# First full version: two spectral convolution layers with group norms fused into one forward and one inverse transform, hand-synchronised

A Trainium2 kernel in raw Bass, reviewed for correctness before it was run.

## The reference

~~~python
import numpy as np
import jax
import jax.numpy as jnp
def _softmax(x, axis=-1):
    return jax.nn.softmax(x, axis=axis)
def _gelu(x):
    return jax.nn.gelu(x, approximate=True)
def _silu(x):
    return jax.nn.silu(x)
def _sigmoid(x):
    return jax.nn.sigmoid(x)
def _layernorm(x, axis=-1, eps=1e-5):
    m = jnp.mean(x, axis=axis, keepdims=True)
    v = jnp.var(x, axis=axis, keepdims=True)
    return (x - m) / jnp.sqrt(v + eps)
def _scatter_add(tgt, idx, src, axis=0):
    return tgt.at[idx].add(src)
def _segment_sum(src, seg, n):
    return jax.ops.segment_sum(src, seg, n)
kernel_name = 'mk_conv_preact_d2_conv_nhwc64_e7ce08'
def setup_inputs(seed: int = 0):
    np.random.seed(seed)
    _w = jnp.asarray
    def _rec_inputs():
        import jax
        import jax.numpy as jnp
        _gk = jax.random.key(seed)
        x = -0.000125 + 0.9999 * jax.random.normal(jax.random.fold_in(_gk, 1), (8, 256, 256, 64), jnp.float32)
        return x
    x = _rec_inputs()
    def _L0_conv_setup():
        import jax, jax.numpy as jnp
        import numpy as np
        MODES = 12
        IN_C = 64
        OUT_C = 64
        key = jax.random.key(seed)
        k1, k2, k3 = jax.random.split(key, 3)
        x = jax.random.normal(k1, (8, 256, 256, IN_C), dtype=jnp.float32)
        w_real = jax.random.normal(k2, (IN_C, OUT_C, MODES, MODES), dtype=jnp.float32) * 0.01
        w_imag = jax.random.normal(k3, (IN_C, OUT_C, MODES, MODES), dtype=jnp.float32) * 0.01
        return {'x': x, 'w_real': w_real, 'w_imag': w_imag}
    _L0_conv_all = _L0_conv_setup()
    _L0_conv_in = {k: v for k, v in _L0_conv_all.items() if k in ('w_real', 'w_imag', )}
    del _L0_conv_all
    def _L1_conv_setup():
        import jax, jax.numpy as jnp
        import numpy as np
        M0F, M0B, M1 = (16, 16, 17)
        key = jax.random.key(seed)
        k1, k2, k3 = jax.random.split(key, 3)
        X = jax.random.normal(k1, (16, 128, 128, 64), dtype=jnp.float32)
        kernel_re = jax.random.uniform(k2, (32, 17, 64, 64), dtype=jnp.float32)
        kernel_im = jax.random.uniform(k3, (32, 17, 64, 64), dtype=jnp.float32)
        return {'X': X, 'kernel_re': kernel_re, 'kernel_im': kernel_im}
    _L1_conv_all = _L1_conv_setup()
    _L1_conv_in = {k: v for k, v in _L1_conv_all.items() if k in ('kernel_re', 'kernel_im', )}
    del _L1_conv_all
    return {
        "x": x,
        "L0_conv_w_real": _L0_conv_in["w_real"],
        "L0_conv_w_imag": _L0_conv_in["w_imag"],
        "L1_conv_kernel_re": _L1_conv_in["kernel_re"],
        "L1_conv_kernel_im": _L1_conv_in["kernel_im"],
    }
def reference(x, L0_conv_w_real, L0_conv_w_imag, L1_conv_kernel_re, L1_conv_kernel_im):
    import jax
    import jax.numpy as jnp
    def _L0_conv_ref(x, w_real, w_imag):
        import jax, jax.numpy as jnp
        import numpy as np
        MODES = 12
        IN_C = 64
        OUT_C = 64
        xc = jnp.transpose(x, (0, 3, 1, 2)).astype(jnp.complex64)
        x_ft = jnp.fft.fft2(xc, axes=(-2, -1))
        x_ft = x_ft[:, :, :MODES, :MODES]
        w = w_real + 1j * w_imag
        out_ft = jnp.einsum('bcmn,comn->bomn', x_ft, w)
        B = x.shape[0]
        H, W = (x.shape[1], x.shape[2])
        out_full = jnp.zeros((B, OUT_C, H, W), dtype=jnp.complex64)
        out_full = out_full.at[:, :, :MODES, :MODES].set(out_ft)
        out = jnp.fft.ifft2(out_full, axes=(-2, -1))
        return jnp.transpose(jnp.real(out), (0, 2, 3, 1))
    def _L1_conv_ref(X, kernel_re, kernel_im):
        import jax, jax.numpy as jnp
        import numpy as np
        M0F, M0B, M1 = (16, 16, 17)
        kernel = kernel_re + 1j * kernel_im
        Co = kernel.shape[-2]
        s1, s2 = (X.shape[-3], X.shape[-2])
        Xf = jnp.fft.rfftn(X, axes=(-3, -2), norm='forward')
        Yf = jnp.zeros(Xf.shape[:-1] + (Co,), dtype=Xf.dtype)
        Yf = Yf.at[:, :M0F, :M1].set(jnp.einsum('xyij,bxyj->bxyi', kernel[:M0F, :M1], Xf[:, :M0F, :M1]))
        Yf = Yf.at[:, -M0B:, :M1].set(jnp.einsum('xyij,bxyj->bxyi', kernel[-M0B:, :M1], Xf[:, -M0B:, :M1]))
        return jnp.fft.irfftn(Yf, axes=(-3, -2), s=(s1, s2), norm='forward')
    def _gn(v, G=32, eps=1e-5):
        B_, H_, W_, C_ = v.shape
        g = v.reshape(B_, H_, W_, G, C_ // G)
        m = jnp.mean(g, axis=(1, 2, 4), keepdims=True)
        s = jnp.var(g, axis=(1, 2, 4), keepdims=True)
        return ((g - m) / jnp.sqrt(s + eps)).reshape(v.shape)
    def _ln_c(v, eps=1e-6):
        m = jnp.mean(v, axis=-1, keepdims=True)
        s = jnp.var(v, axis=-1, keepdims=True)
        return (v - m) / jnp.sqrt(s + eps)
    def _ln_t(v, eps=1e-5):
        m = jnp.mean(v, axis=-1, keepdims=True)
        s = jnp.var(v, axis=-1, keepdims=True)
        return (v - m) / jnp.sqrt(s + eps)
    def _to_tokens(v):
        B_, H_, W_, C_ = v.shape
        return v.reshape(B_, H_ * W_, C_)
    def _from_tokens(t, like):
        return t.reshape(like.shape)
    x = x + _L0_conv_ref(_gn(x), L0_conv_w_real, L0_conv_w_imag)
    x = x + _L1_conv_ref(_gn(x), L1_conv_kernel_re, L1_conv_kernel_im)
    return x
_drawn_inputs = setup_inputs
def setup_inputs(seed=0):
    import zlib
    import numpy as np
    out = dict(_drawn_inputs(seed))
    spreads = {}
    factors = {'L0_conv_w_real': 4.281, 'L0_conv_w_imag': 4.268}
    for name, (base, spread) in spreads.items():
        noise = np.random.default_rng([zlib.crc32(name.encode()), seed]).standard_normal(out[name].shape)
        drawn = base * np.exp(spread * noise) if base else spread * noise
        out[name] = jnp.asarray(drawn.astype(out[name].dtype))
    for name, factor in factors.items():
        out[name] = (out[name] * factor).astype(out[name].dtype)
    return out
~~~

## The kernel

A first version; none has passed the check yet.

The kernel's forward pass reads each image once, computes its low-frequency modes with TensorE matmuls against cosine and sine bases, and gathers group-norm sums with `bn_stats`. Both layers are then applied in mode space: layer 0's effect on the spectrum and variance is derived from the modes, so the second group norm needs no second pass. One merged inverse transform then adds both layers to `x` as images stream through the ring again. Five engines run concurrently under explicit semaphores, and one arena is reused phase by phase to fit SBUF.

~~~python
from contextlib import ExitStack
import numpy as np
import concourse.bass as bass
from concourse import mybir
F32 = mybir.dt.float32
ALU = mybir.AluOpType
ACT = mybir.ActivationFunctionType
AX = mybir.AxisListType
B, H, W, C = 8, 256, 256, 64
P = 128
HT = H // P
WF, WH = 2, W // 2
M0 = 12
MR, NR = 17, 17
MX = 2 * (MR - 1)
MODES = MX * NR
NPIX = H * W
G = C // 2
EPS = 1e-5
SLOTS = 8
WS = WH // SLOTS
SLOT = HT * WF * WS * C
WT = 8
TILES = WH // WT
HB = 2 * MR
NE, NO = NR // 2 + 1, NR // 2
CG = 4
GROUPS = C // CG
BANK = 512
CHUNK = 16
CHUNKS = MODES // CHUNK
KG = CHUNK // 4
QG = 8
QGROUPS = -(-HB // QG)
ZGROUPS = C // 4
FT = SLOTS * HT * WF * 2
def columns(names_widths):
    at, out = 0, {}
    for name, width in names_widths:
        out[name] = (at, width)
        at += width
    return out, at
EARLY, EARLY_W = columns([("rows", HT * WF * 2 * HB), ("even", 2 * NE), ("odd", 2 * NO), ("turn", P), ("flip", P),
                          ("flipturn", P), ("minus_j", P), ("place_re", P), ("place_im", P), ("place_conj", P),
                          ("pair", P), ("pair_top", P), ("spread", P), ("ones", 1), ("eps", 1), ("minus_n_top", 1),
                          ("two_top", 1)])
STEPS = ["group_sums", "mean0", "meansq_x", "mean0_sq", "var0", "inv0", "dc0", "staged0", "staged0_dc", "y0_a", "y0_b",
         "seed_n0", "seed", "yh", "yh_dc", "cross", "cross_yh", "add_modes", "add_conj", "quad", "dquad", "mean1",
         "var1_part", "mean1_sq", "var1", "inv1", "inv1n", "dc1"]
AFTER = {name: i + 1 for i, name in enumerate(STEPS)}
LATE, LATE_W = columns([("ident", P), ("rows_back", HT * P), ("cols_back", W)])
def constants():
    early, late = np.zeros((P, EARLY_W)), np.zeros((P, LATE_W))
    def put(t, where, name, value, row=0):
        a, w = where[name]
        value = value.reshape(value.shape[0], -1)
        t[row:row + value.shape[0], a:a + value.shape[1]] = value
    m, n, h = np.arange(MR), np.arange(NR), np.arange(H)
    angle = 2 * np.pi * ((h[:, None] * m[None, :]) % H) / H
    basis = np.stack([np.cos(angle), np.sin(angle)], -1)
    rows = np.zeros((P, HT, WF, 2, MR, 2))
    for ht in range(HT):
        for wf in range(WF):
            for odd in range(2):
                rows[:, ht, wf, odd] = basis[ht * P:(ht + 1) * P] * (-1 if wf and odd else 1)
    put(early, EARLY, "rows", rows)
    put(early, EARLY, "even", basis[:WH, 0::2].transpose(0, 2, 1))
    put(early, EARLY, "odd", basis[:WH, 1::2].transpose(0, 2, 1))
    eye, none = np.eye(C), np.zeros((C, C))
    blocks = {"turn": [[none, -eye], [eye, none]], "flip": [[eye, none], [none, -eye]],
              "flipturn": [[none, eye], [eye, none]], "minus_j": [[none, eye], [-eye, none]]}
    for name, b in blocks.items():
        put(early, EARLY, name, np.block(b).T)
    put(early, EARLY, "place_re", np.hstack([0.5 * eye, none]))
    put(early, EARLY, "place_im", np.hstack([none, 0.5 * eye]))
    put(early, EARLY, "place_conj", np.hstack([none, -0.5 * eye]))
    pair = np.kron(np.eye(G), np.ones((2, 2))) / (2 * NPIX)
    put(early, EARLY, "pair", np.block([[pair, pair], [pair, pair]]))
    put(early, EARLY, "pair_top", np.block([[pair, pair], [none, none]]))
    put(early, EARLY, "spread", np.tile(np.kron(np.eye(G), np.ones((1, 2))), (1, 2)) / (2 * NPIX))
    put(early, EARLY, "ones", np.ones((P, 1)))
    put(early, EARLY, "eps", np.full((P, 1), EPS))
    top = np.repeat([1.0, 0.0], C)[:, None]
    put(early, EARLY, "minus_n_top", -NPIX * top)
    put(early, EARLY, "two_top", 2 * top)
    put(late, LATE, "ident", np.eye(P))
    back = basis.transpose(1, 2, 0).reshape(HB, H)
    put(late, LATE, "rows_back", back)
    put(late, LATE, "rows_back", back, row=C)
    weight = np.where(n == 0, 1.0, 2.0)[:, None]
    put(late, LATE, "cols_back", (basis.transpose(2, 1, 0) * weight).reshape(2 * NR, W))
    return early.astype(np.float32), late.astype(np.float32)
def spectral_layers(nc, x, w_re, w_im, k_re, k_im, early_c, late_c, out):
    ctx = ExitStack()
    with ctx:
        def sb(name, width):
            return ctx.enter_context(nc.sbuf_tensor(name, [P, width], F32))
        def sem(name):
            return ctx.enter_context(nc.semaphore(name))
        ring = sb("ring", SLOTS * SLOT)
        xm = sb("xm", MODES * B)
        arena = sb("arena", MODES * 2 * B + C // 2 * W)
        early = sb("early", EARLY_W)
        late = sb("late", LATE_W)
        small = sb("small", 16 * B)
        banks = ctx.enter_context(nc.psum_tensor("banks", [P, 8, BANK], F32))
        def const(name, rows=P):
            t, where = (early, EARLY) if name in EARLY else (late, LATE)
            a, w = where[name]
            return t[0:rows, a:a + w]
        xs = ring[:, :].rearrange("p (s ht wf w c) -> p s ht wf w c", s=SLOTS, ht=HT, wf=WF, w=WS)
        xpos = ring[:, :].rearrange("p (hf pos g two) -> p hf g pos two", hf=2, g=G, two=2)
        xmv = xm[:, :].rearrange("p (m n b) -> p m n b", n=NR, b=B)
        def part(a, w, rows=P):
            return arena[0:rows, a:a + w], a + w
        rows_f, at = part(0, C * WH, 2 * HB)
        rows_t, at = part(at, 2 * HB * C)
        cols_f, at = part(at, 2 * MR * NR)
        bn, at = part(at, 2 * G * 6)
        sqa, at = part(at, 2 * G * 2)
        sqb, at = part(at, 2 * G * 2)
        sumsq, at = part(at, B * G)
        assert at <= arena.shape[1]
        rows_f = rows_f.rearrange("k (c w) -> k c w", c=C)
        rows_tv = rows_t.rearrange("w (k c) -> w k c", c=C)
        cols_fv = cols_f.rearrange("p (q m n) -> p q m n", q=2, m=MR)
        bnv = bn.rearrange("p (hf g six) -> p hf g six", hf=2, g=G)
        bns = bn.rearrange("p (hg eo three) -> p hg eo three", eo=2, three=3)
        sumsqv = sumsq.rearrange("p (b g) -> p b g", b=B)
        L0 = M0 * M0
        w0, at0 = part(0, C * L0)
        xs0, at0x = part(at0, L0 * 2 * B)
        y0, at1 = part(at0x, L0 * 2 * B, C)
        yh, at1 = part(at1, L0 * B)
        tmp, at1 = part(at1, L0 * B)
        w0v = w0.rearrange("p (o f) -> p o f", f=L0)
        xs0v = xs0.rearrange("p (m n v b) -> p m n v b", m=M0, n=M0, v=2)
        xs0f = xs0.rearrange("p (f v b) -> p f v b", v=2, b=B)
        y0v = y0.rearrange("p (m n vb) -> p m n vb", m=M0, n=M0)
        y0f = y0.rearrange("p (f v b) -> p f v b", v=2, b=B)
        res, atr = part(0, MODES * 2 * B, C)
        assert atr <= at0
        raw, at2 = part(at0, 2 * CHUNK * C)
        assert at2 <= at0x
        raw2, at3 = part(at0x, 2 * CHUNK * C)
        kt, at3 = part(at3, 2 * CHUNK * C)
        assert at3 <= at1
        xst, at3 = part(at1, 2 * CHUNK * 2 * B)
        assert at3 <= arena.shape[1]
        rawv = raw.rearrange("p (k g ri e j) -> p k g ri e j", k=2, g=KG, ri=2, e=2)
        raw2v = raw2.rearrange("p (k g e rj) -> p k g e rj", k=2, g=KG, e=2)
        ktv = kt.rearrange("p (k f i) -> p k f i", k=2, f=CHUNK)
        xstv = xst.rearrange("p (k f v b) -> p k f v b", k=2, f=CHUNK, v=2)
        resv = res.rearrange("p (m n v b) -> p m n v b", n=NR, v=2, b=B)
        resf = res.rearrange("p (f vb) -> p f vb", vb=2 * B)
        tb = early[0:C, 0:HB * 2 * NR].rearrange("o (m r q n) -> o m r q n", m=MR, r=2, q=2)
        tbf = early[0:C, 0:HB * 2 * NR].rearrange("o (k nb) -> o k nb", k=HB)
        qs = xm[0:2 * NR, 0:C // 2 * P].rearrange("nb (o q k) -> nb o q k", q=2, k=C)
        qso = xm[0:2 * NR, 0:C // 2 * P].rearrange("nb (o qk) -> nb o qk", qk=P)
        z, _ = part(atr, C // 2 * W)
        zv = z.rearrange("p (w o) -> p w o", o=C // 2)
        def vec(i, rows=P):
            return small[0:rows, i * B:(i + 1) * B]
        gsum, mean0, mean0_sq, var0, std0, inv0, dc0, quad, dquad = (vec(i) for i in range(9))
        mean1, mean1_sq, var1, std1, inv1, inv1n, meansq_x = (vec(i) for i in range(9, 16))
        consts_loaded = sem("consts_loaded")
        x_loaded = [sem(f"x_loaded{s}") for s in range(SLOTS)]
        rows_done, rows_stored = sem("rows_done"), sem("rows_stored")
        turned, turn_stored = sem("turned"), sem("turn_stored")
        cols_done, cols_stored = sem("cols_done"), sem("cols_stored")
        modes_done, modes_stored = sem("modes_done"), sem("modes_stored")
        stats_done, stat_step, sumsq_done = sem("stats_done"), sem("stat_step"), sem("sumsq_done")
        w0_loaded = sem("w0_loaded")
        pe_mix, act_mix, dve_mix = sem("pe_mix"), sem("act_mix"), sem("dve_mix")
        y0_done, y0_stored = sem("y0_done"), sem("y0_stored")
        res_cleared = sem("res_cleared")
        k_loaded = [sem(f"k_loaded{i}") for i in range(2)]
        regrouped, kt_done, kt_act, kt_dve = sem("regrouped"), sem("kt_done"), sem("kt_act"), sem("kt_dve")
        staged, turned_done, turned_stored = sem("staged"), sem("turned_done"), sem("turned_stored")
        mixed, summed = sem("mixed"), sem("summed")
        qs_cleared, tb_cleared, tb_minus = sem("qs_cleared"), sem("tb_cleared"), sem("tb_minus")
        tb_ready, q_done, q_stored = sem("tb_ready"), sem("q_done"), sem("q_stored")
        z_done, z_stored = sem("z_done"), sem("z_stored")
        field_done, added = sem("field_done"), sem("added")
        stored = [sem(f"stored{s}") for s in range(SLOTS)]
        x_dram = x.rearrange("b (ht p) (wf s w) c -> b s ht p wf (w c)", p=P, wf=WF, s=SLOTS)
        out_dram = out.rearrange("b (ht p) (wf s w) c -> b s ht p wf (w c)", p=P, wf=WF, s=SLOTS)
        k_dram = [k.rearrange("x y i j -> (x y i j)").rearrange("(k g p ej) -> k p g ej", g=KG, p=P, ej=2 * C)
                  for k in (k_re, k_im)]
        block = ctx.enter_context(nc.Block())
        @block.sync
        def _(sp):
            sp.dma_start(early[:, :], early_c).then_inc(consts_loaded, 16)
            sp.dma_start(late[:, :], late_c).then_inc(consts_loaded, 16)
            def load_x(b, s):
                for ht in range(HT):
                    src = x_dram[bass.ds(b, 1), s, ht].rearrange("b p wf n -> p (b wf) n")
                    sp.dma_start(xs[:, s, ht].rearrange("p wf w c -> p wf (w c)"), src).then_inc(x_loaded[s], 16)
            for s in range(SLOTS):
                load_x(0, s)
            with sp.Fori(1, B) as b:
                for s in range(SLOTS):
                    sp.wait_ge(rows_done, (b - 1) * TILES + 2 * s + 2)
                    if s % 4 == 0:
                        sp.wait_ge(stats_done, (b - 1) * 2 + s // 4 + 1)
                    load_x(b, s)
            sp.wait_ge(cols_done, B)
            sp.wait_ge(turned, B * GROUPS)
            sp.dma_start(w0v[0:C], w_re.rearrange("c o m n -> c o (m n)")).then_inc(w0_loaded, 16)
            sp.dma_start(w0v[C:P], w_im.rearrange("c o m n -> c o (m n)")).then_inc(w0_loaded, 16)
            def load_k(k, i):
                for ri in range(2):
                    src = k_dram[ri][k] if isinstance(k, int) else \
                        k_dram[ri][bass.ds(k, 1)].rearrange("k p g ej -> p (k g) ej")
                    sp.dma_start(rawv[:, i, :, ri].rearrange("p g e j -> p g (e j)"), src).then_inc(k_loaded[i], 16)
            sp.wait_ge(y0_done, 5)
            load_k(0, 0)
            load_k(1, 1)
            with sp.Fori(1, CHUNKS // 2) as kk:
                for i in range(2):
                    sp.wait_ge(regrouped, (kk - 1) * 2 + i + 1)
                    load_k(2 * kk + i, i)
            def write_out(b, s, k):
                sp.wait_ge(added, k * FT + (s + 1) * (FT // SLOTS))
                for ht in range(HT):
                    dst = out_dram[bass.ds(b, 1), s, ht].rearrange("b p wf n -> p (b wf) n")
                    sp.dma_start(dst, xs[:, s, ht].rearrange("p wf w c -> p wf (w c)")).then_inc(stored[s], 16)
            def image(k, b, again):
                for s in range(SLOTS):
                    write_out(b, s, k)
                    if again and s >= 2:
                        sp.wait_ge(stored[s - 2], k * 32 + 32)
                        load_x(k, s - 2)
                if again:
                    for s in (SLOTS - 2, SLOTS - 1):
                        sp.wait_ge(stored[s], k * 32 + 32)
                        load_x(k, s)
            image(0, B - 1, True)
            with sp.Fori(1, B - 1) as k:
                image(k, k - 1, True)
            image(B - 1, B - 2, False)
            for s in range(SLOTS):
                sp.wait_ge(stored[s], B * 32)
        @block.tensor
        def _(pe):
            row_basis = const("rows").rearrange("p (ht wf k) -> p ht wf k", ht=HT, wf=WF)
            def row_product(b, t, i):
                ht, wf = i // WF, i % WF
                if i == 0:
                    pe.wait_ge(x_loaded[t // 2], b * 32 + 32)
                    if not (isinstance(b, int) and b == 0 and t < 4):
                        pe.wait_ge(rows_stored, b * TILES + t - 3)
                last = nc.tensor.matmul(banks[0:2 * HB, t % 4], row_basis[:, ht, wf],
                                        xs[:, t // 2, ht, wf, (t % 2) * WT:(t % 2 + 1) * WT, :],
                                        start=(i == 0), stop=(i == HT * WF - 1))
                if i == HT * WF - 1:
                    last.then_inc(rows_done, 1)
            def turn_group(b, g, first):
                if g == 0:
                    pe.wait_ge(rows_stored, b * TILES + TILES)
                if not first:
                    pe.wait_ge(turn_stored, b * GROUPS + g - 1)
                    if g < 2:
                        pe.wait_ge(modes_stored, b * 2)
                elif g >= 2:
                    pe.wait_ge(turn_stored, g - 1)
                for j in range(CG):
                    last = nc.tensor.transpose(banks[:, 4 + g % 2, j * 2 * HB:(j + 1) * 2 * HB],
                                               rows_f[:, g * CG + j, :], const("ident")[0:2 * HB, 0:2 * HB])
                last.then_inc(turned, 1)
            def column_modes(b, first):
                pe.wait_ge(turn_stored, b * GROUPS + GROUPS)
                if not first:
                    pe.wait_ge(cols_stored, b * 2)
                for odd, name, width in ((0, "even", 2 * NE), (1, "odd", 2 * NO)):
                    for m in range(MR):
                        k = (odd * MR + m) * 2 * C
                        last = nc.tensor.matmul(banks[:, 6 + odd, m * width:(m + 1) * width],
                                                rows_t[:, k:k + 2 * C], const(name), start=True, stop=True)
                last.then_inc(cols_done, 1)
            def complex_modes(b):
                pe.wait_ge(cols_stored, b * 2 + 2)
                for minus, mats in ((0, ("ident", "turn")), (1, ("flip", "flipturn"))):
                    for q in range(2):
                        src = cols_fv[:, q, 16:0:-1, :] if minus else cols_fv[:, q, 0:16, :]
                        last = nc.tensor.matmul(banks[:, 4 + minus, 0:MODES // 2], const(mats[q]), src,
                                                start=(q == 0), stop=(q == 1))
                    last.then_inc(modes_done, 1)
            pe.wait_ge(consts_loaded, 32)
            for t in range(TILES):
                for i in range(4):
                    row_product(0, t, i)
            def forward(b, first):
                for t in range(4):
                    for i in range(4):
                        row_product(b, t, i)
                        turn_group(b - 1, t * 4 + i, first)
                for t in range(4, TILES):
                    for i in range(4):
                        row_product(b, t, i)
                    if t == 4:
                        column_modes(b - 1, first)
                    if t == 7:
                        complex_modes(b - 1)
            forward(1, True)
            with pe.Fori(2, B) as b:
                forward(b, False)
            for g in range(GROUPS):
                turn_group(B - 1, g, False)
            column_modes(B - 1, False)
            complex_modes(B - 1)
            pe.wait_ge(sumsq_done, B)
            pe.wait_ge(cols_stored, 2 * B)
            for b in range(B):
                last = nc.tensor.matmul(banks[0:G, 6, b:b + 1], sumsqv[:, b, :], const("ones"), start=True, stop=True)
            last.then_inc(pe_mix, 1)
            pe.wait_ge(modes_stored, 2 * B)
            nc.tensor.matmul(banks[:, 7, 0:B], const("pair_top"), xm[:, 0:B], start=True, stop=True)
            pe.wait_ge(dve_mix, AFTER["group_sums"])
            nc.tensor.matmul(banks[:, 7, B:2 * B], const("spread", G), gsum[0:G], start=True, stop=True
                             ).then_inc(pe_mix, 1)
            pe.wait_ge(dve_mix, AFTER["staged0_dc"])
            for t in range(3):
                nc.tensor.matmul(banks[:, t, 0:48 * B], const("minus_j"), xs0f[:, t * 48:(t + 1) * 48, 0, :],
                                 start=True, stop=True).then_inc(pe_mix, 1)
            pe.wait_ge(w0_loaded, 32)
            for f in range(L0):
                if f % 48 == 0:
                    pe.wait_ge(act_mix, 2 + f // 48)
                last = nc.tensor.matmul(banks[0:C, 3 + f // 32, (f % 32) * 2 * B:(f % 32 + 1) * 2 * B],
                                        w0v[:, :, f], xs0f[:, f], start=True, stop=True)
                if f % 32 == 31 or f == L0 - 1:
                    last.then_inc(y0_done, 1)
            pe.wait_ge(y0_stored, 3)
            pe.wait_ge(dve_mix, AFTER["y0_b"])
            for t in range(3):
                for v, name in enumerate(("place_re", "place_im")):
                    nc.tensor.matmul(banks[:, t, 0:48 * B], const(name, C), y0f[:, t * 48:(t + 1) * 48, v, :],
                                     start=(v == 0), stop=(v == 1))
            for v, name in enumerate(("place_re", "place_conj")):
                last = nc.tensor.matmul(banks[:, 3, 0:(M0 - 1) * B], const(name, C),
                                        y0v[:, M0 - 1:0:-1, 0, v * B:(v + 1) * B], start=(v == 0), stop=(v == 1))
            last.then_inc(pe_mix, 1)
            pe.wait_ge(dve_mix, AFTER["dquad"])
            nc.tensor.matmul(banks[:, 4, 0:B], const("pair_top"), xm[:, 0:B], start=True, stop=True)
            nc.tensor.matmul(banks[:, 4, B:2 * B], const("pair"), dquad, start=True, stop=True).then_inc(pe_mix, 1)
            def prepare(k, i, reused):
                pe.wait_ge(regrouped, k + 1)
                if reused:
                    pe.wait_ge(kt_act, k - 1)
                    pe.wait_ge(kt_dve, k - 1)
                for e in range(2):
                    for g in range(KG):
                        last = nc.tensor.transpose(banks[:, 2 * i + e, g * P:(g + 1) * P], raw2v[:, i, g, e, :],
                                                   const("ident"))
                    last.then_inc(kt_done, 1)
                pe.wait_ge(staged, k + 1)
                if reused:
                    pe.wait_ge(turned_stored, k - 1)
                nc.tensor.matmul(banks[:, 4 + i, 0:CHUNK * B], const("minus_j"), xstv[:, i, :, 0, :],
                                 start=True, stop=True).then_inc(turned_done, 1)
            def mix(k, i, reused):
                pe.wait_ge(kt_act, k + 1)
                pe.wait_ge(kt_dve, k + 1)
                pe.wait_ge(turned_stored, k + 1)
                if reused:
                    pe.wait_ge(summed, k - 1)
                for f in range(CHUNK):
                    last = nc.tensor.matmul(banks[0:C, 6 + i, f * 2 * B:(f + 1) * 2 * B], ktv[:, i, f], xstv[:, i, f],
                                            start=True, stop=True)
                last.then_inc(mixed, 1)
            prepare(0, 0, False)
            prepare(1, 1, False)
            mix(0, 0, False)
            prepare(2, 0, True)
            mix(1, 1, False)
            with pe.Fori(1, CHUNKS // 2 - 1) as kk:
                prepare(2 * kk + 1, 1, True)
                mix(2 * kk, 0, True)
                prepare(2 * kk + 2, 0, True)
                mix(2 * kk + 1, 1, True)
            prepare(CHUNKS - 1, 1, True)
            mix(CHUNKS - 2, 0, True)
            mix(CHUNKS - 1, 1, True)
            def inverse(k, first):
                pe.wait_ge(tb_ready, k + 1)
                for j in range(QGROUPS):
                    if not (first and j < 2):
                        pe.wait_ge(q_stored, k * QGROUPS + j - 1)
                    for c in range(min(QG, HB - j * QG)):
                        last = nc.tensor.transpose(banks[0:2 * NR, j % 2, c * C:(c + 1) * C], tbf[:, j * QG + c, :],
                                                   const("ident")[0:C, 0:C])
                    last.then_inc(q_done, 1)
                pe.wait_ge(q_stored, k * QGROUPS + QGROUPS)
                if first:
                    pe.wait_ge(qs_cleared, 1)
                for zg in range(ZGROUPS):
                    if not (first and zg < 2):
                        pe.wait_ge(z_stored, k * ZGROUPS + zg - 1)
                    for c in range(2):
                        last = nc.tensor.matmul(banks[:, 2 + zg % 2, c * W:(c + 1) * W], qso[:, 2 * zg + c, :],
                                                const("cols_back", 2 * NR), start=True, stop=True)
                    last.then_inc(z_done, 1)
                pe.wait_ge(z_stored, k * ZGROUPS + ZGROUPS)
                for t in range(FT):
                    s, ht, wf, q = t // 8, t // 4 % 2, t // 2 % 2, t % 2
                    if not (first and t < 4):
                        pe.wait_ge(added, k * FT + t - 3)
                    w_at = wf * WH + s * WS
                    rows = slice(q * C, q * C + HB)
                    a = LATE["rows_back"][0] + ht * P
                    nc.tensor.matmul(banks[:, 4 + t % 4, :], late[rows, a:a + P], zv[rows, w_at:w_at + WS, :],
                                     start=True, stop=True).then_inc(field_done, 1)
            inverse(0, True)
            with pe.Fori(1, B) as k:
                inverse(k, False)
        @block.scalar
        def _(act):
            def store_rows(b, t, reused):
                act.wait_ge(rows_done, b * TILES + t + 1)
                if reused and t == 0:
                    act.wait_ge(turned, b * GROUPS)
                nc.scalar.copy(rows_f[:, :, t * WT:(t + 1) * WT].rearrange("k c w -> k w c"),
                               banks[0:2 * HB, t % 4, :].rearrange("k (w c) -> k w c", c=C)).then_inc(rows_stored, 1)
            def store_turned(b, g, reused):
                act.wait_ge(turned, b * GROUPS + g + 1)
                if reused and g == 0:
                    act.wait_ge(cols_done, b)
                nc.scalar.copy(rows_tv[:, :, g * CG:(g + 1) * CG].rearrange("w k c -> w c k"),
                               banks[:, 4 + g % 2, 0:CG * 2 * HB].rearrange("w (c k) -> w c k", c=CG)
                               ).then_inc(turn_stored, 1)
            def store_columns(b, reused):
                act.wait_ge(cols_done, b + 1)
                if reused:
                    act.wait_ge(modes_done, 2 * b)
                for odd, n in ((0, NE), (1, NO)):
                    nc.scalar.copy(cols_fv[:, :, :, odd::2].rearrange("p q m n -> p m q n"),
                                   banks[:, 6 + odd, 0:MR * 2 * n].rearrange("p (m q n) -> p m q n", m=MR, q=2)
                                   ).then_inc(cols_stored, 1)
            def store_modes(b):
                act.wait_ge(modes_done, 2 * b + 2)
                for minus in range(2):
                    dst = xm[:, :].rearrange("p (f b) -> p f b", b=B)[:, minus * MODES // 2:(minus + 1) * MODES // 2,
                                                                     bass.ds(b, 1)]
                    nc.scalar.copy(dst, banks[:, 4 + minus, 0:MODES // 2].rearrange("p (f b) -> p f b", b=1)
                                   ).then_inc(modes_stored, 1)
            for t in range(TILES):
                store_rows(0, t, False)
            def forward(b, first):
                for g in range(GROUPS):
                    store_turned(b - 1, g, not first)
                for t in range(5):
                    store_rows(b, t, True)
                store_columns(b - 1, not first)
                for t in range(5, 8):
                    store_rows(b, t, True)
                store_modes(b - 1)
                for t in range(8, TILES):
                    store_rows(b, t, True)
            forward(1, True)
            with act.Fori(2, B) as b:
                forward(b, False)
            for g in range(GROUPS):
                store_turned(B - 1, g, True)
            store_columns(B - 1, True)
            store_modes(B - 1)
            act.wait_ge(dve_mix, AFTER["var0"])
            nc.scalar.activation(std0, var0, ACT.Sqrt, bias=const("eps")).then_inc(act_mix, 1)
            for t in range(3):
                act.wait_ge(pe_mix, 3 + t)
                nc.scalar.copy(xs0f[:, t * 48:(t + 1) * 48, 1, :],
                               banks[:, t, 0:48 * B].rearrange("p (f b) -> p f b", b=B)).then_inc(act_mix, 1)
            for t, n in ((0, 32), (2, 32), (4, 16)):
                act.wait_ge(y0_done, t + 1)
                nc.scalar.copy(y0[:, t * BANK:t * BANK + n * 2 * B], banks[0:C, 3 + t, 0:n * 2 * B]
                               ).then_inc(y0_stored, 1)
            act.wait_ge(dve_mix, AFTER["var1"])
            nc.scalar.activation(std1, var1, ACT.Sqrt, bias=const("eps")).then_inc(act_mix, 1)
            def prepare(k, i, reused):
                act.wait_ge(kt_done, 2 * k + 1)
                if reused:
                    act.wait_ge(mixed, k - 1)
                nc.scalar.copy(ktv[:, i, :, 0::2], banks[:, 2 * i, :].rearrange("p (f i) -> p f i", f=CHUNK)
                               ).then_inc(kt_act, 1)
                act.wait_ge(turned_done, k + 1)
                nc.scalar.copy(xstv[:, i, :, 1, :], banks[:, 4 + i, 0:CHUNK * B].rearrange("p (f b) -> p f b", b=B)
                               ).then_inc(turned_stored, 1)
            prepare(0, 0, False)
            prepare(1, 1, False)
            with act.Fori(1, CHUNKS // 2) as kk:
                prepare(2 * kk, 0, True)
                prepare(2 * kk + 1, 1, True)
            def inverse(k):
                for j in range(QGROUPS):
                    n = min(QG, HB - j * QG)
                    act.wait_ge(q_done, k * QGROUPS + j + 1)
                    nc.scalar.copy(qs[:, :, :, j * QG:j * QG + n].rearrange("nb o q k -> nb k q o"),
                                   banks[0:2 * NR, j % 2, 0:n * C].rearrange("nb (k q o) -> nb k q o", q=2, o=C // 2)
                                   ).then_inc(q_stored, 1)
                for zg in range(ZGROUPS):
                    act.wait_ge(z_done, k * ZGROUPS + zg + 1)
                    nc.scalar.copy(zv[:, :, 2 * zg:2 * zg + 2].rearrange("p w o -> p o w"),
                                   banks[:, 2 + zg % 2, :].rearrange("p (o w) -> p o w", o=2)).then_inc(z_stored, 1)
            act.wait_ge(qs_cleared, 1)
            inverse(0)
            with act.Fori(1, B) as k:
                inverse(k)
        @block.gpsimd
        def _(pool):
            pool.wait_ge(y0_done, 5)
            nc.gpsimd.memset(res, 0.0).then_inc(res_cleared, 1)
            def regroup(k, i, loads, reused):
                pool.wait_ge(k_loaded[i], loads * 32)
                if reused:
                    pool.wait_ge(kt_done, 2 * k - 2)
                for ri in range(2):
                    last = nc.gpsimd.tensor_copy(raw2v[:, i, :, :, ri * C:(ri + 1) * C], rawv[:, i, :, ri])
                last.then_inc(regrouped, 1)
            pool.wait_ge(pe_mix, 6)
            pool.wait_ge(dve_mix, AFTER["dquad"])
            regroup(0, 0, 1, False)
            regroup(1, 1, 1, False)
            with pool.Fori(1, CHUNKS // 2) as kk:
                regroup(2 * kk, 0, kk + 1, True)
                regroup(2 * kk + 1, 1, kk + 1, True)
            pool.wait_ge(staged, CHUNKS)
            nc.gpsimd.memset(xm[:, :], 0.0).then_inc(qs_cleared, 1)
        @block.vector
        def _(dve):
            def statistics(b):
                for hf in range(2):
                    for s in range(4 * hf, 4 * hf + 4):
                        dve.wait_ge(x_loaded[s], b * 32 + 32)
                    for g in range(G):
                        last = nc.vector.bn_stats(bnv[:, hf, g, :], xpos[:, hf, g])
                    last.then_inc(stats_done, 1)
                dve.wait_ge(stats_done, 2 * b + 2)
                nc.vector.tensor_tensor(sqa.rearrange("p (x y) -> p x y", y=2), bns[:, :, :, 1], bns[:, :, :, 1],
                                        ALU.mult).then_inc(stat_step, 1)
                dve.wait_ge(stat_step, 2 * b + 1)
                nc.vector.scalar_tensor_tensor(sqb.rearrange("p (x y) -> p x y", y=2),
                                               sqa.rearrange("p (x y) -> p x y", y=2), float(SLOTS // 2 * SLOT // C),
                                               bns[:, :, :, 2], ALU.mult, ALU.add).then_inc(stat_step, 1)
                dve.wait_ge(stat_step, 2 * b + 2)
                nc.vector.tensor_reduce(sumsqv[:, bass.ds(b, 1), :].rearrange("p b g -> p (b g)"),
                                        sqb.rearrange("p (hf g eo) -> p g hf eo", hf=2, g=G), AX.XY,
                                        ALU.add).then_inc(sumsq_done, 1)
            with dve.Fori(0, B) as b:
                statistics(b)
            done = [0]
            def step(name, ins):
                done[0] += 1
                assert AFTER[name] == done[0]
                ins.then_inc(dve_mix, 1)
            def after(name):
                dve.wait_ge(dve_mix, AFTER[name])
            v = nc.vector
            dve.wait_ge(pe_mix, 1)
            step("group_sums", v.tensor_copy(gsum[0:G], banks[0:G, 6, 0:B]))
            dve.wait_ge(pe_mix, 2)
            step("mean0", v.tensor_copy(mean0, banks[:, 7, 0:B]))
            step("meansq_x", v.tensor_copy(meansq_x, banks[:, 7, B:2 * B]))
            after("meansq_x")
            step("mean0_sq", v.tensor_tensor(mean0_sq, mean0, mean0, ALU.mult))
            after("mean0_sq")
            step("var0", v.tensor_tensor(var0, meansq_x, mean0_sq, ALU.subtract))
            dve.wait_ge(act_mix, 1)
            step("inv0", v.reciprocal(inv0, std0))
            dve.wait_ge(modes_stored, 2 * B)
            step("dc0", v.scalar_tensor_tensor(dc0, mean0, const("minus_n_top"), xm[:, 0:B], ALU.mult, ALU.add))
            after("dc0")
            step("staged0", v.tensor_tensor(xs0v[:, :, :, 0, :], xmv[:, 0:M0, 0:M0, :],
                                            inv0.rearrange("p (m n b) -> p m n b", m=1, n=1
                                                           ).broadcast_to([P, M0, M0, B]), ALU.mult))
            after("staged0")
            step("staged0_dc", v.tensor_tensor(xs0[:, 0:B], dc0, inv0, ALU.mult))
            for t, name in ((1, "y0_a"), (3, "y0_b")):
                dve.wait_ge(y0_done, t + 1)
                step(name, v.tensor_copy(y0[:, t * BANK:(t + 1) * BANK], banks[0:C, 3 + t, :]))
            dve.wait_ge(y0_stored, 3)
            dve.wait_ge(res_cleared, 1)
            after("y0_b")
            resm = res.rearrange("p (m n vb) -> p m n vb", m=MX, n=NR)
            step("seed_n0", v.tensor_scalar(resm[:, 0:M0, 0, :], y0v[:, :, 0, :], 1.0 / NPIX, None, ALU.mult))
            step("seed", v.tensor_scalar(resm[:, 0:M0, 1:M0, :], y0v[:, :, 1:M0, :], 0.5 / NPIX, None, ALU.mult))
            dve.wait_ge(pe_mix, 6)
            step("yh", v.tensor_copy(yh.rearrange("p (t f) -> p t f", t=3), banks[:, 0:3, 0:48 * B]))
            after("yh")
            step("yh_dc", v.tensor_scalar(yh[:, 0:B], banks[:, 0, 0:B], const("two_top"), None, ALU.mult))
            after("yh_dc")
            xsel = xmv[:, 0:M0, 0:M0, :].rearrange("p m n b -> p m (n b)")
            yhm = yh.rearrange("p (m nb) -> p m nb", m=M0)
            step("cross", v.scalar_tensor_tensor(tmp.rearrange("p (m nb) -> p m nb", m=M0), xsel, 2.0, yhm,
                                                 ALU.mult, ALU.add))
            after("cross")
            step("cross_yh", v.tensor_tensor(tmp, tmp, yh, ALU.mult))
            step("add_modes", v.tensor_tensor(xsel, xsel, yhm, ALU.add))
            step("add_conj", v.tensor_tensor(xmv[:, MX - M0 + 1:MX, 0, :], xmv[:, MX - M0 + 1:MX, 0, :],
                                             banks[:, 3, 0:(M0 - 1) * B].rearrange("p (m b) -> p m b", b=B), ALU.add))
            after("add_conj")
            step("quad", v.tensor_reduce(quad, tmp.rearrange("p (f b) -> p b f", b=B), AX.X, ALU.add))
            after("quad")
            step("dquad", v.scalar_tensor_tensor(dquad, quad, 2.0, tmp[:, 0:B], ALU.mult, ALU.subtract))
            dve.wait_ge(pe_mix, 7)
            step("mean1", v.tensor_copy(mean1, banks[:, 4, 0:B]))
            step("var1_part", v.scalar_tensor_tensor(inv1, banks[:, 4, B:2 * B], 1.0 / NPIX, meansq_x, ALU.mult,
                                                     ALU.add))
            after("var1_part")
            step("mean1_sq", v.tensor_tensor(mean1_sq, mean1, mean1, ALU.mult))
            after("mean1_sq")
            step("var1", v.tensor_tensor(var1, inv1, mean1_sq, ALU.subtract))
            dve.wait_ge(act_mix, 5)
            step("inv1", v.reciprocal(inv1, std1))
            after("inv1")
            step("inv1n", v.tensor_scalar(inv1n, inv1, 1.0 / NPIX, None, ALU.mult))
            step("dc1", v.scalar_tensor_tensor(xm[:, 0:B], mean1, const("minus_n_top"), xm[:, 0:B], ALU.mult,
                                               ALU.add))
            after("dc1")
            xf = xm[:, :].rearrange("p (f b) -> p f b", b=B)
            def prepare(k, i, reused):
                if reused:
                    dve.wait_ge(mixed, k - 1)
                v.tensor_tensor(xstv[:, i, :, 0, :], xf[:, bass.ds(k * CHUNK, CHUNK), :],
                                inv1n.rearrange("p (f b) -> p f b", f=1).broadcast_to([P, CHUNK, B]), ALU.mult
                                ).then_inc(staged, 1)
                dve.wait_ge(kt_done, 2 * k + 2)
                v.tensor_copy(ktv[:, i, :, 1::2], banks[:, 2 * i + 1, :].rearrange("p (f i) -> p f i", f=CHUNK)
                              ).then_inc(kt_dve, 1)
            def add_up(k, i):
                dve.wait_ge(mixed, k + 1)
                dst = resf[:, bass.ds(k * CHUNK, CHUNK), :]
                v.tensor_tensor(dst, dst, banks[0:C, 6 + i, 0:CHUNK * 2 * B].rearrange("p (f vb) -> p f vb", f=CHUNK),
                                ALU.add).then_inc(summed, 1)
            prepare(0, 0, False)
            prepare(1, 1, False)
            add_up(0, 0)
            prepare(2, 0, True)
            add_up(1, 1)
            with dve.Fori(1, CHUNKS // 2 - 1) as kk:
                prepare(2 * kk + 1, 1, True)
                add_up(2 * kk, 0)
                prepare(2 * kk + 2, 0, True)
                add_up(2 * kk + 1, 1)
            prepare(CHUNKS - 1, 1, True)
            add_up(CHUNKS - 2, 0)
            add_up(CHUNKS - 1, 1)
            dve.wait_ge(summed, CHUNKS)
            v.memset(tb[:, 0, 1], 0.0).then_inc(tb_cleared, 1)
            dve.wait_ge(tb_cleared, 1)
            def bases(k, b):
                plus = resv[:, 1:MR - 1, :, :, bass.ds(b, 1)].rearrange("o m n v b -> o m v (n b)")
                minus = resv[:, MR:MX, :, :, bass.ds(b, 1)].rearrange("o m n v b -> o m v (n b)")
                edge = resv[:, 0:MR:MR - 1, :, :, bass.ds(b, 1)].rearrange("o m n v b -> o m v (n b)")
                inner, back = tb[:, 1:MR - 1], tb[:, MR - 2:0:-1]
                v.tensor_copy(back[:, :, 0], minus)
                v.tensor_scalar(back[:, :, 1, 0], minus[:, :, 1], -1.0, None, ALU.mult)
                v.tensor_copy(back[:, :, 1, 1], minus[:, :, 0]).then_inc(tb_minus, 1)
                v.tensor_copy(tb[:, 0:MR:MR - 1, 0], edge)
                v.tensor_scalar(tb[:, MR - 1, 1, 0], edge[:, 1, 1], -1.0, None, ALU.mult)
                v.tensor_copy(tb[:, MR - 1, 1, 1], edge[:, 1, 0])
                dve.wait_ge(tb_minus, k + 1)
                v.tensor_tensor(inner[:, :, 0], inner[:, :, 0], plus, ALU.add)
                v.tensor_tensor(inner[:, :, 1, 0], inner[:, :, 1, 0], plus[:, :, 1], ALU.add)
                v.tensor_tensor(inner[:, :, 1, 1], inner[:, :, 1, 1], plus[:, :, 0], ALU.subtract
                                ).then_inc(tb_ready, 1)
            def image(k, more):
                for t in range(FT):
                    s, ht, wf, q = t // 8, t // 4 % 2, t // 2 % 2, t % 2
                    if t % 8 == 0:
                        dve.wait_ge(x_loaded[s], k * 32 + B * 32)
                    if t == FT // 2 and more:
                        dve.wait_ge(q_done, k * QGROUPS + QGROUPS)
                        bases(k + 1, k)
                    dve.wait_ge(field_done, k * FT + t + 1)
                    dst = xs[:, s, ht, wf, :, q * (C // 2):(q + 1) * (C // 2)]
                    v.tensor_tensor(dst, dst, banks[:, 4 + t % 4, :].rearrange("p (w o) -> p w o", o=C // 2),
                                    ALU.add).then_inc(added, 1)
            bases(0, B - 1)
            image(0, True)
            with dve.Fori(1, B - 1) as k:
                image(k, True)
            image(B - 1, False)
_INS = ["x", "L0_conv_w_real", "L0_conv_w_imag", "L1_conv_kernel_re", "L1_conv_kernel_im"]
def kernel(**inputs):
    import numpy as _np
    import concourse.bacc as _bacc
    from concourse import mybir as _mybir
    from concourse.bass_utils import run_bass_kernel_spmd as _run
    nc = _bacc.Bacc("TRN2", target_bir_lowering=False, num_devices=1, dynamic_dma_scratch_size=1024)
    early_c, late_c = constants()
    arrays = {name: _np.ascontiguousarray(inputs[name]) for name in _INS}
    arrays["early_c"], arrays["late_c"] = early_c, late_c
    args = [nc.dram_tensor(f"in_{n}", a.shape, _mybir.dt.from_np(a.dtype), kind="ExternalInput").ap()
            for n, a in arrays.items()]
    out = nc.dram_tensor("out_0", (B, H, W, C), _mybir.dt.float32, kind="ExternalOutput").ap()
    spectral_layers(nc, *args, out)
    r = _run(nc, [{f"in_{n}": a for n, a in arrays.items()}], core_ids=[0])
    return r.results[0]["out_0"]
~~~

## The check

The check is the build for the chip, then a run in the instruction-level simulator with its race detector on. The run must end, and the outputs must be finite and agree with the reference within bounds. The ways it can end:

A. it passes
B. a data race: two accesses to the same memory (SBUF, PSUM or DRAM) that nothing orders, a PSUM bank conflict among them
C. a semaphore race: a wait that different increments can meet, or an increment or clear that is not ordered with a wait and can change what the wait sees
D. deadlock or hang: instructions wait on each other for ever, whether the build finds the cycle, the simulator stops, or the run times out
E. NaN or inf turns up in an output or on the way
F. wrong values: finite, but they differ from the reference by more than the check allows
G. a read of memory that was never written or still holds another tile's data, or an access out of bounds
H. the build refuses the kernel: no space, an operand or instruction that the hardware rules do not allow, or a check of the builder such as low-precision accumulation
I. the chip stops the program with an error

## The review, before the run

**Space.** The tensors are `ring` 131072, `xm` 17408, `arena` 67584, `early` 6360, `late` 2560 and `small` 512 bytes per partition. That is 225496, plus 1024 of scratch, against 229376. The Trainium skill's SBUF page gives 224 KiB active, so it fits. PSUM is exactly eight banks.

**Arena aliasing.**
- `w0` (0–9216) lands on `rows_f` and `rows_t` only after `sp.wait_ge(cols_done, B)` and `turned, B * GROUPS`.
- `res` is cleared after `y0_done, 5`, when every read of `w0` has finished.
- `raw` (9216–11264) reuses `xs0` after the same count.
- `raw2` and `kt` cover `y0`, `yh` and part of `tmp`. Pool first waits for `pe_mix, 6` and `AFTER["dquad"]`, after the last reads of all three.
- `z` (8704–16896) ends exactly at the arena's end. It is written only behind `z_done`, which follows all mixing on PE.
- `tb` covers `early` columns 0–1156, including `minus_j`. `dve.wait_ge(summed, CHUNKS)` comes first.

**Ring.** Reload waits for `rows_done, (b - 1) * TILES + 2 * s + 2` and for the matching half of `stats_done`. In the last phase the chain is `added`, store, `stored[s]`, load, `x_loaded[s] >= k * 32 + B * 32`. The forward pass leaves 8·32 = 256, which matches k = 0.

**PSUM banks.**
- Row tiles wait for `rows_stored, b * TILES + t - 3`, which is tile t−4's store, also across images.
- Banks 4 and 5 alternate between turns and modes. `modes_stored, b * 2` guards g < 2.
- `inverse` at j = 0 waits for only `k*5-1`, though bank 0 was last used at j = 4. The earlier `q_stored, k * QGROUPS + QGROUPS` already covers it.
- Field tiles wait for `added, k * FT + t - 3`, which is correct for four banks.
- Several `start=True` matmuls share a bank. They use disjoint columns and none accumulates later, so clearing bits while data stays is harmless. Real accumulations have a bank to themselves while open.

**Counts and deadlock.** `kt_done` rises twice per chunk; ACT waits for 2k+1, DVE for 2k+2 and Pool for 2k−2. PE mixes 0–31 through the loop and 32, 33 after it. DVE's order matches. ACT's rows 0–4, columns, rows 5–7, modes order satisfies PE's waits at t = 4 and t = 7. `STEPS` agrees with the DVE call order, and the builder asserts it.

**Same-engine hazards.** Dependent DVE steps wait for their producer. `sqb` is rewritten without waiting for the previous `tensor_reduce`. However, DVE waits for its own later `stats_done` first, and that increment follows the reduce. In `bases`, `tb_minus` separates the minus copies from the in-place adds. `q_done` precedes the next rewrite.

**Uninitialised reads.** `qs` pads 34 rows to 64, and Pool clears `xm` after `staged, CHUNKS`. `tb[:, 0, 1]` is memset once. The halves of `kt`, all five pieces of `y0` and both `v` halves of the staged modes are fully written.

**Mathematics.** The modes hold [Re; −Im]. `minus_j` yields the operand for −Im(Y), which is what `bases` expects. Index 16 is m = −16 and is treated as negative. `cols_back` weights 1 and 2 with seeds 1/N and 0.5/N reproduce the real part of layer 0's inverse. The conjugate goes to rows 21–31 of n = 0, from m = 11 to 1. `2*quad - tmp_dc` counts the full spectrum once. `bn_stats` over 256 positions × 2 gives one channel per parity, so 256·mean² + M2 is the sum of squares.

**Operands.** No DVE instruction reads two PSUM tensors. Pool never touches PSUM. Matmuls stay at 512 columns or fewer. The field operands start at partitions 0 or 64, and neighbouring row tiles go to different banks.

**Least trusted.** Access-pattern forms that only the builder can settle deserve the least trust: `bn_stats` on a `[256, 2]` view, slices such as `tb[:, MR - 2:0:-1]`, and merges through a size-one dynamic dimension such as `(n b)` and `(b wf)`. The hardware supports the resulting patterns, and the rest of the code matches shapes deliberately.

A 0.66, B 0.07, C 0.02, D 0.03, E 0.01, F 0.07, G 0.02, H 0.11, I 0.01

Forecast: A

## The result

The version passed the check.

## Why

The pass shows that the build accepted the kernel and that the detector found no race on that run. It also shows the values stayed within bounds. Why each place holds is read from the code; no variant was run.

**Ring slots.** A slot has two forward readers. The reload waits for `rows_done, (b - 1) * TILES + 2 * s + 2`, the second row tile of that slot, and for `stats_done` at `s % 4 == 0`. On the output side, `added` orders the store, `stored[s]` orders the reload, and `x_loaded[s], k * 32 + B * 32` orders the next add. Eight forward loads of 2·16 give 256, which is the threshold at k = 0. Dropping the `stats_done` wait would let a load overwrite data that `bn_stats` still reads (not run).

**Arena.** `w0` waits for `cols_done, B` and `turned, B * GROUPS`. `res` and `raw` wait for `y0_done, 5`, the last matmul that reads `w0` and `xs0`. Pool writes `raw2` over `y0` only after `pe_mix, 6` and `AFTER["dquad"]`; `kt`, which covers the end of `y0`, all of `yh` and part of `tmp`, is written behind `kt_done`, which follows Pool's copies. Waiting for `y0_done, 4` instead would leave the last 16 mode products, which still read `w0`, open to the clear of `res` (not run).

**Banks.** Row tile t reuses bank t % 4 after `b * TILES + t - 3` stores, which includes tile t − 4. Field tiles follow the same rule with `added`. Their row half is q = t % 2 and their bank is 4 + t % 4, so one bank always receives the same half. In this stage two halves therefore never write one bank. In `inverse`, j = 0 waits only for `k * QGROUPS - 1`, short of the j = 4 store in the same bank. The earlier wait for `q_stored, k * QGROUPS + QGROUPS` closes that gap. Without it, the matmuls that read `qso` could also run before ScalarE's last copies into `qs` (not run).

**Chunk pipeline.** `kt_done` rises twice per chunk, so Pool's `2 * k - 2` means that both groups of transposes of chunk k − 2 have finished. ScalarE waits for 2k + 1 and VectorE for 2k + 2, one parity each. Counting one increment per chunk would give waits that pass early (not run).

**Same-engine order.** VectorE steps that read an earlier step's output wait on that step or a later one, and `tb_minus` separates the mirrored copies from the in-place adds. The kernel's own `assert AFTER[name] == done[0]` keeps the numbers equal to the code order.

**Values.** The forward stage yields [Re; −Im]. Row 16 is m = −16, and `edge` gives it the negated sine sign. Seeds of 1/N and 0.5/N meet `cols_back` weights of 1 and 2. The term `2 * quad - tmp` counts the zero mode once and the others twice, which stands in for the missing half spectrum. A wrong sign here would leave the schedule clean and show only in the computed values (not run).

**Space.** The tensors take 225496 bytes per partition. With `dynamic_dma_scratch_size=1024` they fit in 229376; with 16 KiB of scratch per partition they would not.

The evidence does not settle the error margin, nor which waits are redundant. `pe.wait_ge(qs_cleared, 1)`, for example, follows copies that ScalarE already held behind that semaphore.

## On a chip

The run was in a simulator, so timing on silicon and the margin against the bounds there remain open. The Trainium skill's PSUM page says that two engines in one bank and quadrant at the same time raise an error and can give wrong data; the code's semaphores order every such pair traced here, but no chip run is shown. `ACT.Sqrt` on hardware is a table fit, and its effect on the two norms is likewise not shown.

## The review in hindsight

The forecast was right. The deciding step was checking reuse with numbers in each arena phase and bank, above all the `inverse` case. There the local wait `k*5-1` looks one short, and the review found the earlier `q_stored` wait that covers it. Reading only the local line would have suggested a race.

Two points were weaker than the code allows. The review says `STEPS` order is something "the builder asserts"; it is a plain Python `assert` inside `step`, part of the kernel itself. On field tiles it notes that "neighbouring row tiles go to different banks" and that the `added` wait is correct for four banks, which already keeps tiles of one bank apart. A further fact is that t and t + 4 share both bank and q, so in this stage no bank receives two row halves.

The access-pattern forms were what the review trusted least, with H at 0.11, and were left open with "only the builder can settle". The pass settled them. The shapes of most could have been worked out from the code, but whether the builder accepts them could not.

## What to carry to other kernels

When a wait on a rotating buffer looks one count short at the start of a new trip, look for an earlier wait on the same engine that already covers the last use before calling it a race. When one arena serves several phases, list the last reader of every overlaid region and find the count that includes it. For matmuls that use different row halves of the array, check that no PSUM bank can receive both halves at once, since the Trainium skill's PSUM page says different row tiles may not write one bank at once.
